# Reordered channel chunks in the convolution layers, with split final stores and a later filter load

A Trainium2 kernel in raw Bass, reviewed for correctness before it was run.

## The reference

~~~python
import numpy as np
import jax
import jax.numpy as jnp
def _softmax(x, axis=-1):
    return jax.nn.softmax(x, axis=axis)
def _gelu(x):
    return jax.nn.gelu(x, approximate=True)
def _silu(x):
    return jax.nn.silu(x)
def _sigmoid(x):
    return jax.nn.sigmoid(x)
def _layernorm(x, axis=-1, eps=1e-05):
    m = jnp.mean(x, axis=axis, keepdims=True)
    v = jnp.var(x, axis=axis, keepdims=True)
    return (x - m) / jnp.sqrt(v + eps)
def _scatter_add(tgt, idx, src, axis=0):
    return tgt.at[idx].add(src)
def _segment_sum(src, seg, n):
    return jax.ops.segment_sum(src, seg, n)
kernel_name = 'mk_conv_preact_d4_conv_nchw2048_r4_1588b6'
def setup_inputs(seed: int=0):
    np.random.seed(seed)
    _w = jnp.asarray
    def _rec_inputs():
        import jax
        import jax.numpy as jnp
        _gk = jax.random.key(seed)
        x = -0.0003929 + 0.9999 * jax.random.normal(jax.random.fold_in(_gk, 1), (4, 512, 16, 32), jnp.float32)
        return x
    x = _rec_inputs()
    def _L0_conv_setup():
        import jax, jax.numpy as jnp
        import numpy as np
        B, T, H, DH = (4, 512, 16, 32)
        D = H * DH
        F = 1024
        E = 8
        TOP_K = 2
        key = jax.random.key(seed)
        ks = jax.random.split(key, 5)
        s_in = 1.0 / np.sqrt(D)
        s_f = 1.0 / np.sqrt(F)
        return {'stm': jax.random.normal(ks[0], (B, T, H, DH), dtype=jnp.float32), 'gate_w': jax.random.normal(ks[1], (E, D), dtype=jnp.float32) * s_in, 'w1': jax.random.normal(ks[2], (E, F, D), dtype=jnp.float32) * s_in, 'w2': jax.random.normal(ks[3], (E, D, F), dtype=jnp.float32) * s_f, 'w3': jax.random.normal(ks[4], (E, F, D), dtype=jnp.float32) * s_in}
    _L0_conv_all = _L0_conv_setup()
    _L0_conv_in = {k: v for k, v in _L0_conv_all.items() if k in ('gate_w', 'w1', 'w2', 'w3')}
    del _L0_conv_all
    def _L1_conv_setup():
        import jax, jax.numpy as jnp
        import numpy as np
        B, L, H, D = (4, 512, 16, 32)
        KERNEL_SIZES = (3, 7, 15)
        C = H * D
        def _causal_dwconv(x_flat, w):
            k = w.shape[-1]
            return jax.lax.conv_general_dilated(x_flat, w, window_strides=(1,), padding=[(k - 1, 0)], dimension_numbers=('NCH', 'OIH', 'NCH'), feature_group_count=x_flat.shape[1])
        key = jax.random.key(seed)
        k0, k1, k2, k3, k4 = jax.random.split(key, 5)
        x = jax.random.normal(k0, (B, L, H, D), dtype=jnp.float32)
        w3 = jax.random.normal(k1, (C, 1, 3), dtype=jnp.float32) * 0.02
        w7 = jax.random.normal(k2, (C, 1, 7), dtype=jnp.float32) * 0.02
        w15 = jax.random.normal(k3, (C, 1, 15), dtype=jnp.float32) * 0.02
        bound = 1.0 / np.sqrt(3 * D)
        w_mix = jax.random.uniform(k4, (D, 3 * D), dtype=jnp.float32, minval=-bound, maxval=bound)
        return {'x': x, 'w3': w3, 'w7': w7, 'w15': w15, 'w_mix': w_mix}
    _L1_conv_all = _L1_conv_setup()
    _L1_conv_in = {k: v for k, v in _L1_conv_all.items() if k in ('w3', 'w7', 'w15', 'w_mix')}
    del _L1_conv_all
    def _L2_conv_setup():
        import jax, jax.numpy as jnp
        import numpy as np
        B, L, H, D = (4, 512, 16, 32)
        KERNEL_SIZES = (3, 7, 15)
        C = H * D
        def _causal_dwconv(x_flat, w):
            k = w.shape[-1]
            return jax.lax.conv_general_dilated(x_flat, w, window_strides=(1,), padding=[(k - 1, 0)], dimension_numbers=('NCH', 'OIH', 'NCH'), feature_group_count=x_flat.shape[1])
        key = jax.random.key(seed)
        k0, k1, k2, k3, k4 = jax.random.split(key, 5)
        x = jax.random.normal(k0, (B, L, H, D), dtype=jnp.float32)
        w3 = jax.random.normal(k1, (C, 1, 3), dtype=jnp.float32) * 0.02
        w7 = jax.random.normal(k2, (C, 1, 7), dtype=jnp.float32) * 0.02
        w15 = jax.random.normal(k3, (C, 1, 15), dtype=jnp.float32) * 0.02
        bound = 1.0 / np.sqrt(3 * D)
        w_mix = jax.random.uniform(k4, (D, 3 * D), dtype=jnp.float32, minval=-bound, maxval=bound)
        return {'x': x, 'w3': w3, 'w7': w7, 'w15': w15, 'w_mix': w_mix}
    _L2_conv_all = _L2_conv_setup()
    _L2_conv_in = {k: v for k, v in _L2_conv_all.items() if k in ('w3', 'w7', 'w15', 'w_mix')}
    del _L2_conv_all
    def _L3_conv_setup():
        import jax, jax.numpy as jnp
        import numpy as np
        B, L, H, D = (4, 512, 16, 32)
        KERNEL_SIZES = (3, 7, 15)
        C = H * D
        def _causal_dwconv(x_flat, w):
            k = w.shape[-1]
            return jax.lax.conv_general_dilated(x_flat, w, window_strides=(1,), padding=[(k - 1, 0)], dimension_numbers=('NCH', 'OIH', 'NCH'), feature_group_count=x_flat.shape[1])
        key = jax.random.key(seed)
        k0, k1, k2, k3, k4 = jax.random.split(key, 5)
        x = jax.random.normal(k0, (B, L, H, D), dtype=jnp.float32)
        w3 = jax.random.normal(k1, (C, 1, 3), dtype=jnp.float32) * 0.02
        w7 = jax.random.normal(k2, (C, 1, 7), dtype=jnp.float32) * 0.02
        w15 = jax.random.normal(k3, (C, 1, 15), dtype=jnp.float32) * 0.02
        bound = 1.0 / np.sqrt(3 * D)
        w_mix = jax.random.uniform(k4, (D, 3 * D), dtype=jnp.float32, minval=-bound, maxval=bound)
        return {'x': x, 'w3': w3, 'w7': w7, 'w15': w15, 'w_mix': w_mix}
    _L3_conv_all = _L3_conv_setup()
    _L3_conv_in = {k: v for k, v in _L3_conv_all.items() if k in ('w3', 'w7', 'w15', 'w_mix')}
    del _L3_conv_all
    return {'x': x, 'L0_conv_gate_w': _L0_conv_in['gate_w'], 'L0_conv_w1': _L0_conv_in['w1'], 'L0_conv_w2': _L0_conv_in['w2'], 'L0_conv_w3': _L0_conv_in['w3'], 'L1_conv_w3': _L1_conv_in['w3'], 'L1_conv_w7': _L1_conv_in['w7'], 'L1_conv_w15': _L1_conv_in['w15'], 'L1_conv_w_mix': _L1_conv_in['w_mix'], 'L2_conv_w3': _L2_conv_in['w3'], 'L2_conv_w7': _L2_conv_in['w7'], 'L2_conv_w15': _L2_conv_in['w15'], 'L2_conv_w_mix': _L2_conv_in['w_mix'], 'L3_conv_w3': _L3_conv_in['w3'], 'L3_conv_w7': _L3_conv_in['w7'], 'L3_conv_w15': _L3_conv_in['w15'], 'L3_conv_w_mix': _L3_conv_in['w_mix']}
def reference(x, L0_conv_gate_w, L0_conv_w1, L0_conv_w2, L0_conv_w3, L1_conv_w3, L1_conv_w7, L1_conv_w15, L1_conv_w_mix, L2_conv_w3, L2_conv_w7, L2_conv_w15, L2_conv_w_mix, L3_conv_w3, L3_conv_w7, L3_conv_w15, L3_conv_w_mix):
    import jax
    import jax.numpy as jnp
    def _L0_conv_ref(stm, gate_w, w1, w2, w3):
        import jax, jax.numpy as jnp
        import numpy as np
        B, T, H, DH = (4, 512, 16, 32)
        D = H * DH
        F = 1024
        E = 8
        TOP_K = 2
        b, t, h, dh = stm.shape
        d = h * dh
        x = stm.reshape(b * t, d)
        logits = x @ gate_w.T
        top_logit, top_idx = jax.lax.top_k(logits, TOP_K)
        gw = jax.nn.softmax(top_logit.astype(jnp.float32), axis=1).astype(x.dtype)
        out = jnp.zeros_like(x)
        n_expert = w1.shape[0]
        for e in range(n_expert):
            we = jnp.sum(jnp.where(top_idx == e, gw, jnp.zeros_like(gw)), axis=1)
            gate = jax.nn.silu(x @ w1[e].T)
            up = x @ w3[e].T
            y = gate * up @ w2[e].T
            out = out + we[:, None] * y
        return out.reshape(b, t, h, dh)
    def _L1_conv_ref(x, w3, w7, w15, w_mix):
        import jax, jax.numpy as jnp
        import numpy as np
        B, L, H, D = (4, 512, 16, 32)
        KERNEL_SIZES = (3, 7, 15)
        C = H * D
        def _causal_dwconv(x_flat, w):
            k = w.shape[-1]
            return jax.lax.conv_general_dilated(x_flat, w, window_strides=(1,), padding=[(k - 1, 0)], dimension_numbers=('NCH', 'OIH', 'NCH'), feature_group_count=x_flat.shape[1])
        b, l, h, d = x.shape
        n_scales = 3
        x_flat = x.reshape(b, l, h * d).transpose(0, 2, 1)
        outs = [_causal_dwconv(x_flat, w) for w in (w3, w7, w15)]
        y = jnp.concatenate(outs, axis=1)
        y = y.reshape(b, h, n_scales * d, l).transpose(0, 3, 1, 2)
        return jnp.einsum('blhm,dm->blhd', y, w_mix)
    def _L2_conv_ref(x, w3, w7, w15, w_mix):
        import jax, jax.numpy as jnp
        import numpy as np
        B, L, H, D = (4, 512, 16, 32)
        KERNEL_SIZES = (3, 7, 15)
        C = H * D
        def _causal_dwconv(x_flat, w):
            k = w.shape[-1]
            return jax.lax.conv_general_dilated(x_flat, w, window_strides=(1,), padding=[(k - 1, 0)], dimension_numbers=('NCH', 'OIH', 'NCH'), feature_group_count=x_flat.shape[1])
        b, l, h, d = x.shape
        n_scales = 3
        x_flat = x.reshape(b, l, h * d).transpose(0, 2, 1)
        outs = [_causal_dwconv(x_flat, w) for w in (w3, w7, w15)]
        y = jnp.concatenate(outs, axis=1)
        y = y.reshape(b, h, n_scales * d, l).transpose(0, 3, 1, 2)
        return jnp.einsum('blhm,dm->blhd', y, w_mix)
    def _L3_conv_ref(x, w3, w7, w15, w_mix):
        import jax, jax.numpy as jnp
        import numpy as np
        B, L, H, D = (4, 512, 16, 32)
        KERNEL_SIZES = (3, 7, 15)
        C = H * D
        def _causal_dwconv(x_flat, w):
            k = w.shape[-1]
            return jax.lax.conv_general_dilated(x_flat, w, window_strides=(1,), padding=[(k - 1, 0)], dimension_numbers=('NCH', 'OIH', 'NCH'), feature_group_count=x_flat.shape[1])
        b, l, h, d = x.shape
        n_scales = 3
        x_flat = x.reshape(b, l, h * d).transpose(0, 2, 1)
        outs = [_causal_dwconv(x_flat, w) for w in (w3, w7, w15)]
        y = jnp.concatenate(outs, axis=1)
        y = y.reshape(b, h, n_scales * d, l).transpose(0, 3, 1, 2)
        return jnp.einsum('blhm,dm->blhd', y, w_mix)
    def _gn(v, G=32, eps=1e-05):
        B_, C_, H_, W_ = v.shape
        g = v.reshape(B_, G, C_ // G, H_, W_)
        m = jnp.mean(g, axis=(2, 3, 4), keepdims=True)
        s = jnp.var(g, axis=(2, 3, 4), keepdims=True)
        return ((g - m) / jnp.sqrt(s + eps)).reshape(v.shape)
    def _ln_c(v, eps=1e-06):
        m = jnp.mean(v, axis=1, keepdims=True)
        s = jnp.var(v, axis=1, keepdims=True)
        return (v - m) / jnp.sqrt(s + eps)
    def _ln_t(v, eps=1e-05):
        m = jnp.mean(v, axis=-1, keepdims=True)
        s = jnp.var(v, axis=-1, keepdims=True)
        return (v - m) / jnp.sqrt(s + eps)
    def _to_tokens(v):
        B_, C_, H_, W_ = v.shape
        return v.reshape(B_, C_, H_ * W_).transpose(0, 2, 1)
    def _from_tokens(t, like):
        B_, C_, H_, W_ = like.shape
        return t.transpose(0, 2, 1).reshape(B_, C_, H_, W_)
    x = x + _L0_conv_ref(_gn(x), L0_conv_gate_w, L0_conv_w1, L0_conv_w2, L0_conv_w3)
    x = x + _L1_conv_ref(_gn(x), L1_conv_w3, L1_conv_w7, L1_conv_w15, L1_conv_w_mix)
    x = x + _L2_conv_ref(_gn(x), L2_conv_w3, L2_conv_w7, L2_conv_w15, L2_conv_w_mix)
    x = x + _L3_conv_ref(_gn(x), L3_conv_w3, L3_conv_w7, L3_conv_w15, L3_conv_w_mix)
    return x
_drawn_inputs = setup_inputs
def setup_inputs(seed=0):
    import zlib
    import numpy as np
    out = dict(_drawn_inputs(seed))
    spreads = {}
    factors = {'L1_conv_w3': 5.098,
     'L1_conv_w7': 3.57,
     'L2_conv_w3': 5.104,
     'L2_conv_w7': 3.575,
     'L3_conv_w3': 5.106,
     'L3_conv_w7': 3.576}
    for name, (base, spread) in spreads.items():
        noise = np.random.default_rng([zlib.crc32(name.encode()), seed]).standard_normal(out[name].shape)
        drawn = base * np.exp(spread * noise) if base else spread * noise
        out[name] = jnp.asarray(drawn.astype(out[name].dtype))
    for name, factor in factors.items():
        out[name] = (out[name] * factor).astype(out[name].dtype)
    return out
~~~

## The kernel before

This version passed the check below.

Parts that the change does not touch are left out, as marked.

~~~python
import concourse.bass as bass
from concourse import mybir
from contextlib import ExitStack
P = 128
BATCH, SEQ, D, F, E = 4, 512, 512, 1024, 8
QUARTERS = SEQ // P
TILES = BATCH * QUARTERS
TOKENS = BATCH * SEQ
TOP_K = 2
KD = D // P
KF = F // P
GROUP = SEQ // 32
GROUP_LANES = GROUP // QUARTERS
EPS = 1e-5
MAX_BLOCKS = (TOP_K * TOKENS + E * (P - 1)) // P
STRIDE = 2
META = 4
ROW = D + META
LOW = -3.0e38
FREE = 1
LAYERS, HEADS, HD = 3, 16, 32
SCALES = (3, 7, 15)
HEAD_IN = len(SCALES) * HD
PHASES = QUARTERS
PAIR = 2
PT = PAIR * QUARTERS
LEAD = 4
CHUNKS = 8
XW = D + 64
def head_place(h):
    start = HEAD_IN * h % D
    if start % P <= P - HEAD_IN:
        return start // P, start % P
    return D // P + (start - 64) // P, (start - 64) % P
def head_taps(h):
    return SCALES[min((HEAD_IN * h + HEAD_IN - 1) // D, 2)]
CHUNK_HEADS = [[h for h in range(HEADS) if head_place(h)[0] == c] for c in range(CHUNKS)]
ORDER = [h for hs in CHUNK_HEADS for h in hs]
MIX_AT, _at = {}, 0
for _h in range(HEADS):
    MIX_AT[_h] = _at
    _at += (head_taps(_h) + 2 * (PHASES - 1)) * HD
MIX_COLS = _at
TAPS = max(SCALES)
MIX_MAX = TAPS * HD
EARLY = 6
def build(nc, x, gate_wT, w13T, w2T, taps, mixT, out):
    f32, f32r, i32, u32 = mybir.dt.float32, mybir.dt.float32r, mybir.dt.int32, mybir.dt.uint32
    ALU, ACT, AX = mybir.AluOpType, mybir.ActivationFunctionType, mybir.AxisListType
    slots_x = nc.dram_tensor("slots_x", [(MAX_BLOCKS + 1 + E) * P, ROW], f32).ap()
    acc = nc.dram_tensor("acc", [TOKENS + P, D], f32).ap()
    with ExitStack() as ctx:
        def sb(name, shape):
            return ctx.enter_context(nc.sbuf_tensor(name, shape, f32))
        ident = sb("ident", [P, P])
        group_mean = sb("group_mean", [P, P])
        taps_sb = sb("taps_sb", [P, LAYERS + 1, HEADS, TAPS])
        mix_sb = sb("mix_sb", [P, LAYERS + 1, 2, HD])
        taps_in = ctx.enter_context(nc.semaphore("taps_in"))
        experts_part(nc, x, gate_wT, w13T, w2T, slots_x, acc, ident, group_mean, taps, mixT, taps_sb, mix_sb, taps_in)
        conv_part(nc, acc, out, ident, group_mean, taps_sb, mix_sb, taps_in)
def wait_apart(eng, semaphore, value, counter):
    eng.wait_ge(semaphore, value)
    eng.sem_inc(counter, 1)
def experts_part(nc, x, gate_wT, w13T, w2T, slots_x, acc, ident, group_mean, taps, mixT, taps_sb, mix_sb, taps_in):
    f32, f32r, i32, u32 = mybir.dt.float32, mybir.dt.float32r, mybir.dt.int32, mybir.dt.uint32
    ALU, ACT, AX = mybir.AluOpType, mybir.ActivationFunctionType, mybir.AxisListType
    x_rows = x.rearrange("b (p q) h w -> b p q (h w)", q=QUARTERS)
    with ExitStack() as ctx:
        def sb(name, shape, dt=f32):
            return ctx.enter_context(nc.sbuf_tensor(name, shape, dt))
        def ps(name, shape):
            return ctx.enter_context(nc.psum_tensor(name, shape, f32))
        def sem(name):
            return ctx.enter_context(nc.semaphore(name))
        w13_raw = sb("w13_raw", [P, KD, 2, F])
# ... lines 77 to 97 left out
        pad_row = y_row[:, :]
        bn = sb("bn", [P, BATCH, QUARTERS, 6])
        mv = sb("mv", [P, BATCH, 2])
        gmv = sb("gmv", [P, BATCH, 2])
        dev = sb("dev", [P, BATCH, 2])
        rstd = sb("rstd", [P, BATCH, 4])
        ids = sb("ids", [P, TILES], i32)
        pad_id = sb("pad_id", [P, 1], i32)
# ... lines 106 to 127 left out
        gate_banks = [gate_ps[:, n, :] for n in range(2)] + [
            hT_ps[:, n * 4:n * 4 + 4, :].rearrange("p k n -> p (k n)") for n in range(2)]
        x_in = [sem(f"x_in{b}") for b in range(BATCH)]
        gate_in = sem("gate_in")
        acc_ready = sem("acc_ready")
# ... lines 133 to 151 left out
        pad_slots_ready = sem("pad_slots_ready")
        pads_in = sem("pads_in")
        rows_ready = sem("rows_ready")
        place_ok = sem("place_ok")
# ... lines 156 to 169 left out
        hT_done = sem("hT_done")
        hT_hi_ok = sem("hT_hi_ok")
        hT_ok = sem("hT_ok")
        down_done = sem("down_done")
        y_ok = sem("y_ok")
        meta_in = sem("meta_in")
        weight_ok = sem("weight_ok")
        w_step = sem("w_step")
        added = sem("added")
        passed = sem("passed")
        block = ctx.enter_context(nc.Block(name="experts"))
        def load_w13(eng, e, k):
            eng.dma_start(w13_raw[:, k], w13T[bass.ds(e, 1), k].rearrange("o p t n -> (o p) t n"))\
               .then_inc(w13_in[k], 16)
        def load_w2(eng, e, half):
            k = slice(half * KF // 2, (half + 1) * KF // 2)
            eng.dma_start(w2_raw[:, k], w2T[bass.ds(e, 1), :, k].rearrange("o p t n -> (o p) t n"))\
               .then_inc(w2_in[half], 16)
        def last_block_of(eng, e):
            return eng.value_load(table[0:1, bass.ds(e, 1)], min_val=0, max_val=MAX_BLOCKS - 1)
        def all_blocks(eng, new_expert, body, after_first):
            def one_expert(e, first, last):
                if not isinstance(e, int):
                    new_expert(e, first)
                body(e, first, True)
                after_first(e, first)
                with eng.If(last > first):
                    with eng.Fori(first + 1, last + 1) as g:
                        body(e, g, False)
            one_expert(0, 0, last_block_of(eng, 0))
            with eng.Fori(1, E) as e:
                one_expert(e, last_block_of(eng, e - 1) + 1, last_block_of(eng, e))
        @block.sync
        def _(sp):
            for b in range(BATCH):
                sp.dma_start(rows[:, b * QUARTERS:(b + 1) * QUARTERS, 0:D], x_rows[b]).then_inc(x_in[b], 16)
            for k in range(KD):
                load_w13(sp, 0, k)
            for half in range(2):
                sp.wait_ge(xT_done, half + 1)
                load_w2(sp, 0, half)
            sp.wait_ge(row_in, 16)
            sp.dma_start(taps_sb[:, 0:LAYERS], taps).then_inc(taps_in, 16)
            sp.dma_start(mix_sb[:, 0:LAYERS], mixT).then_inc(taps_in, 16)
            with sp.Fori(1, E) as e:
                for k in range(KD):
                    sp.wait_ge(w13_ok, (e - 1) * KD + k + 1)
                    load_w13(sp, e, k)
                for half in range(2):
                    sp.wait_ge(w2_ok, (e - 1) * 2 + half + 1)
                    load_w2(sp, e, half)
        @block.gpsimd
        def _(pool):
            steps = [0]
            def step(ins):
                steps[0] += 1
                ins.then_inc(pool_step, 1)
                pool.wait_ge(pool_step, steps[0])
            step(nc.gpsimd.memset(ident[:, :], 0.0))
            step(nc.gpsimd.affine_select(out=ident[:, :], in_=ident[:, :], compare_op=ALU.not_equal, fill=1.0,
                                         base=0, pattern=[[-1, P]], channel_multiplier=1))
            step(nc.gpsimd.memset(group_mean[:, :], 1.0 / GROUP_LANES))
            blocks = group_mean[:, :].rearrange("p (a c) -> p a c", c=GROUP_LANES)
            step(nc.gpsimd.affine_select(out=blocks, in_=blocks, compare_op=ALU.is_ge, fill=0.0, base=0,
                                         pattern=[[-GROUP_LANES, P // GROUP_LANES], [0, GROUP_LANES]],
                                         channel_multiplier=1))
            step(nc.gpsimd.affine_select(out=blocks, in_=blocks, compare_op=ALU.is_ge, fill=0.0,
                                         base=GROUP_LANES - 1,
                                         pattern=[[GROUP_LANES, P // GROUP_LANES], [0, GROUP_LANES]],
                                         channel_multiplier=-1))
            nc.gpsimd.memset(ones, 1.0).then_inc(consts, 1)
            step(nc.gpsimd.memset(before, 1.0))
            step(nc.gpsimd.affine_select(out=before, in_=before, compare_op=ALU.is_ge, fill=0.0,
                                         base=-1, pattern=[[1, P]], channel_multiplier=-1))
            step(nc.gpsimd.memset(pad_row, 0.0))
            step(nc.gpsimd.memset(pad_row[:, D + 1:D + 2], -1.0))
            step(nc.gpsimd.iota(pad_id[:, :], pattern=[[0, 1]], base=TOKENS, channel_multiplier=1))
            step(nc.gpsimd.tensor_copy(pad_row[:, D:D + 1].bitcast(i32), pad_id[:, :]))
            step(nc.gpsimd.iota(ids[:, :].rearrange("p (b q) -> p b q", q=QUARTERS),
                                pattern=[[SEQ, BATCH], [1, QUARTERS]], base=0, channel_multiplier=QUARTERS))
            step(nc.gpsimd.iota(rev[:, :], pattern=[[-1, E]], base=E, channel_multiplier=0,
                                allow_small_or_imprecise_dtypes=True))
            step(nc.gpsimd.iota(thresholds[:, :], pattern=[[P, TILES - 1]], base=P, channel_multiplier=0,
                                allow_small_or_imprecise_dtypes=True))
            step(nc.gpsimd.iota(slot_row, pattern=[[1, P]], base=0, channel_multiplier=0,
# ... lines 255 to 271 left out
            def pad(e):
                pool.indirect_dma_start(
                    out=slots_x[:, :], out_offset=bass.IndirectOffsetOnAxis(pad_slot_id[:, e:e + 1].bitcast(u32), 0),
                    in_=pad_row, in_offset=None).then_inc(pads_in, 16)
            pool.wait_ge(pad_slots_ready, 1)
            for e in range(3):
                pad(e)
            pool.wait_ge(scattered, 16 * TOP_K * TILES)
            pool.wait_ge(pads_in, 16 * 3)
            pool.dma_start(block_row[:, :], slots_x[2 * P:3 * P, 0:D]).then_inc(row_in, 16)
            for e in range(3, E + 1):
                pad(e)
            pool.wait_ge(pads_in, 16 * (E + 1))
            pool.wait_ge(acc_ready, 32)
            def add_block(g):
                wait_apart(pool, y_ok, g + 1 + FREE, passed)
                pool.indirect_dma_start(
                    out=acc[:, :], out_offset=bass.IndirectOffsetOnAxis(meta[:, 0:1].bitcast(u32), 0),
# ... lines 290 to 316 left out
        def _(act):
# ... lines 318 to 347 left out
            def split_w2(e, g0):
                if not isinstance(e, int):
                    act.wait_ge(down_done, g0 + FREE)
                for half in range(2):
                    act.wait_ge(w2_in[half], 16 * (e + 1))
# ... lines 353 to 357 left out
            def hT_high(g):
                act.wait_ge(hT_done, g + 1)
                act.wait_ge(down_done, g + FREE)
                nc.scalar.activation(hT_hi[:, :, :], hT_ps[:, :, :], ACT.Copy).then_inc(hT_hi_ok, 1)
            def weigh_y(g):
                act.wait_ge(down_done, g + 1 + FREE)
                act.wait_ge(weight_ok, g + 1)
                nc.scalar.activation(y_row[:, 0:D], y_ps[:, :], ACT.Copy, scale=weight[:, :]).then_inc(y_ok, 1)
# ... lines 366 to 384 left out
        def _(dve):
# ... lines 386 to 424 left out
            dve.wait_ge(consts, 2)
            dve.wait_ge(logits, BATCH)
            step(nc.vector.tensor_copy(lg[:, :, :].rearrange("p i e -> p (i e)"), y_ps[:, 0:TILES * E]))
            def pick(source, top, which, onehot):
# ... lines 429 to 481 left out
            def block_1_and_pads():
# ... lines 483 to 495 left out
                nc.vector.tensor_copy(pad_slot_id[:, :], pad_slot[:, 0, :]).then_inc(pad_slots_ready, 1)
            def split_w13(e, g0, chunks=range(KD)):
                for k in chunks:
                    dve.wait_ge(w13_hi_ok, KD * e + (k + 1))
# ... lines 500 to 532 left out
        def _(pe):
# ... lines 534 to 541 left out
            def transpose_batch(b):
                pe.wait_ge(normed, b + 1)
                for k in range(KD):
                    if b:
                        pe.wait_ge(gxT_sb, KD * (b - 1) + k + 1)
                    for q in range(QUARTERS):
                        last = nc.tensor.transpose(gate_banks[k][:, q * P:(q + 1) * P],
                                                   rows[:, b * QUARTERS + q, k * P:(k + 1) * P], ident[:, :])
                    last.then_inc(gxT_ps, 1)
            def gate_product(b):
                if b:
                    pe.wait_ge(logits_T_ok, b)
                for k in range(KD):
                    pe.wait_ge(gxT_sb, KD * b + k + 1)
                    last = nc.tensor.matmul(xT_ps[0:E, :], gate_sb[:, k, :], gate_xT[:, b % 2, k, :],
                                            start=(k == 0), stop=(k == KD - 1))
                last.then_inc(gate_done, 1)
            def transpose_logits(b):
                pe.wait_ge(logits_T_ok, b + 1)
                for q in range(QUARTERS):
                    i = b * QUARTERS + q
                    last = nc.tensor.transpose(y_ps[:, i * E:(i + 1) * E], logits_T[:, b % 2, q * P:(q + 1) * P], ident[0:E, 0:E])
                last.then_inc(logits, 1)
            group_means(0)
            group_deviation(0)
# ... lines 567 to 585 left out
            end_0, first_1, end_1 = (
                pe.value_load(table[0:1, E + n:E + n + 1], min_val=0, max_val=TILES // STRIDE) for n in range(3))
            def gather(g, begin, end):
                pe.wait_ge(place_ok, g + 1)
                if g:
# ... lines 591 to 607 left out
            def next_rows(g):
                pe.wait_ge(row_in, 16 * g)
                for k in range(KD):
                    last = nc.tensor.transpose(xT_ps[:, k * P:(k + 1) * P], block_row[:, k * P:(k + 1) * P], ident[:, :])
                last.then_inc(xT_done, 1)
            def down(g, w2_count):
                pe.wait_ge(y_ok, g + FREE)
                pe.wait_ge(w2_ok, w2_count)
                pe.wait_ge(hT_hi_ok, g + 1)
# ... lines 617 to 620 left out
                for k in range(KF):
                    last = nc.tensor.matmul(y_ps[:, :], hT_lo[:, k, :], w2_hi[:, k, :], start=False, stop=(k == KF - 1))
                last.then_inc(down_done, 1)
            def body(e, g, first):
                pe.wait_ge(xT_ok, g + 1)
                for k in range(KD):
                    pe.wait_ge(w13_ok, KD * e + (k + 1))
                    for a, b in ((xT_hi, w13_hi), (xT_hi, w13_lo), (xT_lo, w13_hi)):
                        for t, o in ((0, gate_ps), (1, up_ps)):
                            for n in range(2):
                                last = nc.tensor.matmul(o[:, n, :], a[:, k, :], b[:, k, t, n * 512:(n + 1) * 512],
                                                        start=(k == 0 and a is xT_hi and b is w13_hi),
                                                        stop=(k == KD - 1 and a is xT_lo))
                    last.then_inc(up_done, 1)
                if isinstance(g, int):
                    gather(1, first_1, end_1)
                else:
                    next_rows(g)
                if not isinstance(g, int):
                    down(g - 1, 2 * e if first else 2 * e + 2)
                pe.wait_ge(hidden_ok, g + 1)
                for k in range(KF):
                    last = nc.tensor.transpose(hT_ps[:, k, :], hidden[:, k * P:(k + 1) * P], ident[:, :])
                last.then_inc(hT_done, 1)
            pe.wait_ge(table_ready, 1)
            gather(0, None, end_0)
            all_blocks(pe, lambda e, g: None, body, lambda e, g: None)
            down(last_block_of(pe, E - 1), 2 * E)
def conv_part(nc, acc, out, ident, group_mean, taps_sb, mix_sb, taps_in):
    f32, f32r = mybir.dt.float32, mybir.dt.float32r
    ALU, ACT = mybir.AluOpType, mybir.ActivationFunctionType
    acc_rows = acc[0:TOKENS, :].rearrange("(b p q) n -> b p q n", p=P, q=QUARTERS)
    out_rows = out.rearrange("b (p q) h w -> b p q (h w)", q=QUARTERS)
    STATS, CENTRED, ROOTED, FIRST_CHUNK, NORM_STEPS = 10, 13, 14, 17, 21
    with ExitStack() as ctx:
        def sb(name, shape, dt=f32):
            return ctx.enter_context(nc.sbuf_tensor(name, shape, dt))
        def ps(name, shape):
            return ctx.enter_context(nc.psum_tensor(name, shape, f32))
        def sem(name):
            return ctx.enter_context(nc.semaphore(name))
        tokens = sb("tokens", [P, TILES, D])
        norm = sb("norm", [P, PT, XW])
        ch_hi = [sb(f"ch_hi{i}", [P, PAIR, QUARTERS, LEAD + P], f32r) for i in range(2)]
        ch_lo = [sb(f"ch_lo{i}", [P, PAIR, QUARTERS, LEAD + P], f32r) for i in range(2)]
        mix_hi = sb("mix_hi", [P, MIX_COLS], f32r)
        mix_lo = sb("mix_lo", [P, MIX_COLS], f32r)
        product = [sb(f"product{i}", [P, MIX_MAX]) for i in range(4)]
        mixed = sb("mixed", [P, 2, PAIR * P])
        bn = sb("bn_c", [P, PAIR, QUARTERS, 6])
        mv = sb("mv_c", [P, PAIR, 2])
        gmv = sb("gmv_c", [P, PAIR, 2])
        dev = sb("dev_c", [P, PAIR])
        dev2 = sb("dev2_c", [P, PAIR])
        var = sb("var_c", [P, PAIR])
        std = sb("std_c", [P, PAIR])
        rstd = sb("rstd_c", [P, PAIR])
        chT_ps = ps("chT_ps", [P, PT, P])
        mixed_ps = [ps(f"mixed_ps{i}", [P, 512]) for i in range(2)]
        back_ps = ps("back_ps", [P, 2, PAIR, P])
        stat_ps = ps("stat_ps", [P, 512])
        stat2_ps = ps("stat2_ps", [P, 512])
        half_in = [sem(f"half_in{i}") for i in range(2 * PAIR)]
        rest_in = sem("rest_in")
        zeroed = sem("zeroed")
        norm_step = sem("norm_step")
        stat_done = sem("stat_done")
        root_ok = sem("root_ok")
        chT_done = sem("chT_done")
        ch_hi_ok = sem("ch_hi_ok")
        ch_ok = sem("ch_ok")
        head_done = sem("head_done")
        mixed_ok = sem("mixed_ok")
        back_done = sem("back_done")
        summed = sem("summed")
        product_ok = sem("product_ok")
        mix_hi_ok = sem("mix_hi_ok")
        mix_ok = sem("mix_ok")
        stored = sem("stored")
        passed = sem("passed_c")
        block = ctx.enter_context(nc.Block(name="convolutions"))
        def middle(t, h):
            at = MIX_AT[h] + (PHASES - 1) * HD
            return t[:, at:at + head_taps(h) * HD]
        @block.sync
        def _(sp):
            for n in range(2 * PAIR):
                b, q = n // 2, n % 2 * 2
                sp.dma_start(tokens[:, 2 * n:2 * n + 2, :], acc_rows[b, :, q:q + 2]).then_inc(half_in[n], 16)
            for b in range(PAIR, BATCH):
                sp.dma_start(tokens[:, b * QUARTERS:(b + 1) * QUARTERS, :], acc_rows[b]).then_inc(rest_in, 16)
            for pair in range(2):
                sp.wait_ge(summed, CHUNKS * (2 * (LAYERS - 1) + pair + 1) + FREE)
                for b in range(pair * PAIR, (pair + 1) * PAIR):
                    sp.dma_start(out_rows[b], tokens[:, b * QUARTERS:(b + 1) * QUARTERS, :]).then_inc(stored, 16)
            sp.wait_ge(stored, 16 * BATCH)
        @block.gpsimd
        def _(pool):
            for i in range(2):
                nc.gpsimd.memset(ch_hi[i][:, :, :, 0:LEAD].bitcast(f32), 0.0).then_inc(zeroed, 1)
                nc.gpsimd.memset(ch_lo[i][:, :, :, 0:LEAD].bitcast(f32), 0.0).then_inc(zeroed, 1)
            for h in ORDER:
                for t in (mix_hi, mix_lo):
                    k = head_taps(h)
                    for at in (MIX_AT[h], MIX_AT[h] + (PHASES - 1 + k) * HD):
                        nc.gpsimd.memset(t[:, at:at + (PHASES - 1) * HD].bitcast(f32), 0.0).then_inc(zeroed, 1)
        def layers(eng, stage):
            with eng.Fori(0, LAYERS) as l:
                for pair in range(2):
                    stage(l, pair)
        @block.scalar
        def _(act):
            def root(s):
                act.wait_ge(norm_step, NORM_STEPS * s + ROOTED)
                nc.scalar.activation(std[:, :], var[:, :], ACT.Sqrt).then_inc(root_ok, 1)
            def high(s, c):
                act.wait_ge(chT_done, CHUNKS * s + (c + 1))
                nc.scalar.activation(ch_hi[c % 2][:, :, :, LEAD:].rearrange("p b q n -> p (b q) n"),
                                     chT_ps[:, :, :], ACT.Copy).then_inc(ch_hi_ok, 1)
            def mix_high(l, o):
                h = ORDER[o]
                act.wait_ge(product_ok, HEADS * l + (o + 1))
                nc.scalar.activation(middle(mix_hi, h), product[o % 4][:, 0:head_taps(h) * HD], ACT.Copy).then_inc(mix_hi_ok, 1)
            def evacuate(s, o):
                act.wait_ge(head_done, HEADS * s + (o + 1) + FREE)
                act.wait_ge(back_done, CHUNKS * s + o // 2 + FREE)
                nc.scalar.activation(mixed[:, o % 2, :], mixed_ps[o % 2][:, 0:PAIR * P], ACT.Copy).then_inc(mixed_ok, 1)
            def stage(l, pair):
                s = 2 * l + pair
                for c in range(CHUNKS):
                    if c < CHUNKS - 1:
                        act.wait_ge(head_done, HEADS * s + 2 * c + FREE)
                        high(s, c + 1)
                    if c == 6:
                        root(s + 1)
                    evacuate(s, 2 * c)
                    if c == CHUNKS - 1:
                        high(s + 1, 0)
                    evacuate(s, 2 * c + 1)
                    if pair == 1 and c >= 1:
                        with act.If(l < LAYERS - 1):
                            mix_high(l + 1, 2 * c - 2)
                            mix_high(l + 1, 2 * c - 1)
                if pair == 1:
                    with act.If(l < LAYERS - 1):
                        mix_high(l + 1, HEADS - 2)
                        mix_high(l + 1, HEADS - 1)
# ... lines 768 to 776 left out
        def _(dve):
            def stats(s, pair, b):
                for q in range(QUARTERS):
                    if s is None and q % 2 == 0:
                        dve.wait_ge(half_in[2 * b + q // 2], 16)
                    nc.vector.bn_stats(bn[:, b, q, :], tokens[:, pair * PT + b * QUARTERS + q, :]).then_inc(norm_step, 1)
            def aggregate(s):
                wait_apart(dve, norm_step, NORM_STEPS * s + 8, passed)
                for b in range(PAIR):
                    nc.vector.bn_aggr(mv[:, b, :], bn[:, b, :, :].rearrange("p q s -> p (q s)")).then_inc(norm_step, 1)
            def deviate(s):
# ... lines 788 to 793 left out
            def variance(s):
                dve.wait_ge(stat_done, 2 * s + 2)
                nc.vector.scalar_tensor_tensor(var[:, :], stat2_ps[:, 0:2], EPS, gmv[:, :, 1], ALU.add, ALU.add).then_inc(norm_step, 1)
            def normalise(s, pair):
                dve.wait_ge(root_ok, s + 1)
                nc.vector.reciprocal(rstd[:, :], std[:, :]).then_inc(norm_step, 1)
                dve.wait_ge(norm_step, NORM_STEPS * s + 15)
                dve.wait_ge(chT_done, CHUNKS * s)
                for at, n in ((0, P), (P, D - P), (D, XW - D)):
                    for b in range(PAIR):
# ... lines 804 to 808 left out
            def low(s, c):
                dve.wait_ge(ch_hi_ok, CHUNKS * s + (c + 1))
                nc.vector.tensor_tensor(ch_lo[c % 2][:, :, :, LEAD:].rearrange("p b q n -> p (b q) n"), chT_ps[:, :, :],
                                        ch_hi[c % 2][:, :, :, LEAD:].rearrange("p b q n -> p (b q) n").bitcast(f32),
                                        ALU.subtract).then_inc(ch_ok, 1)
            def add_back(s, pair, c):
                dve.wait_ge(back_done, CHUNKS * s + (c + 1) + FREE)
                for j, h in enumerate(CHUNK_HEADS[c]):
                    t = tokens[:, pair * PT:(pair + 1) * PT, h * HD:(h + 1) * HD]
                    ins = nc.vector.tensor_tensor(t, t, back_ps[:, j, :, :].rearrange("p b (q d) -> p (b q) d", d=HD), ALU.add)
                ins.then_inc(summed, 1)
            def mix_product(l, o):
                h = ORDER[o]
                k = head_taps(h)
                row0 = head_place(h)[1]
                if isinstance(l, int):
                    if o >= 4:
                        dve.wait_ge(mix_ok, HEADS * l + o - 3)
                else:
                    dve.wait_ge(mix_ok, HEADS * l + (o - 3))
                lt = slice(l, l + 1) if isinstance(l, int) else bass.ds(l, 1)
                a = taps_sb[:, lt, h, 0:k].rearrange("p o k -> p (o k)")[:, :, None].to_broadcast([P, k, HD])
                b = mix_sb[:, lt, row0 // 32, :].to_broadcast([P, k, HD])
                nc.vector.tensor_tensor(product[o % 4][:, 0:k * HD].rearrange("p (k d) -> p k d", d=HD), a, b,
                                        ALU.mult).then_inc(product_ok, 1)
            def mix_low(l, o):
                h = ORDER[o]
                dve.wait_ge(mix_hi_ok, HEADS * l + (o + 1))
                nc.vector.tensor_tensor(middle(mix_lo, h), product[o % 4][:, 0:head_taps(h) * HD],
                                        middle(mix_hi, h).bitcast(f32), ALU.subtract).then_inc(mix_ok, 1)
            def stage(l, pair):
                s = 2 * l + pair
                for c in range(CHUNKS):
                    if c == 6:
                        variance(s + 1)
                    if c < CHUNKS - 1:
                        low(s, c + 1)
                    else:
                        low(s + 1, 0)
                    if c == 6:
                        normalise(s + 1, 1 - pair)
                    if c:
                        add_back(s, pair, c - 1)
                    elif pair:
                        add_back(s - 1, 0, CHUNKS - 1)
                    if c < 2:
                        dve.wait_ge(summed, CHUNKS * s + FREE)
                        stats(s + 1, 1 - pair, c)
                    if c == 2:
                        aggregate(s + 1)
                    if c == 4:
                        deviate(s + 1)
                    if pair == 1 and c >= 1:
                        with dve.If(l < LAYERS - 1):
                            mix_product(l + 1, 2 * c - 2)
                            mix_product(l + 1, 2 * c - 1)
                            if c >= 2:
                                mix_low(l + 1, 2 * c - 4)
                                mix_low(l + 1, 2 * c - 3)
                if pair == 1:
                    add_back(s, pair, CHUNKS - 1)
                    with dve.If(l < LAYERS - 1):
                        mix_product(l + 1, HEADS - 2)
                        mix_product(l + 1, HEADS - 1)
                        for o in range(HEADS - 4, HEADS):
                            mix_low(l + 1, o)
            dve.sem_inc(summed, FREE)
            dve.wait_ge(taps_in, 32)
            for o in range(EARLY):
                mix_product(0, o)
                if o >= 3:
                    mix_low(0, o - 3)
            for b in range(PAIR):
                stats(None, 0, b)
            aggregate(0)
            mix_low(0, EARLY - 3)
            deviate(0)
            mix_low(0, EARLY - 2)
            variance(0)
            mix_low(0, EARLY - 1)
            normalise(0, 0)
            low(0, 0)
            for o in range(EARLY, HEADS):
                mix_product(0, o)
                if o >= EARLY + 2:
                    mix_low(0, o - 2)
            mix_low(0, HEADS - 2)
            mix_low(0, HEADS - 1)
            dve.wait_ge(rest_in, 16 * PAIR)
            layers(dve, stage)
        @block.tensor
        def _(pe):
            def mean_over_groups(s, second):
                pe.wait_ge(norm_step, NORM_STEPS * s + (CENTRED if second else STATS))
                if second:
                    ins = nc.tensor.matmul(stat2_ps[:, 0:PAIR], group_mean[:, :], dev2[:, :], start=True, stop=True)
                else:
                    ins = nc.tensor.matmul(stat_ps[:, 0:2 * PAIR], group_mean[:, :], mv[:, :, :].rearrange("p b s -> p (b s)"), start=True, stop=True)
                ins.then_inc(stat_done, 1)
            def transpose_chunk(c):
                at = c * P if c < D // P else (c - D // P) * P + 64
                for i in range(PT):
                    last = nc.tensor.transpose(chT_ps[:, i, :], norm[:, i, at:at + P], ident[:, :])
                last.then_inc(chT_done, 1)
            def head(l, s, o):
                h = ORDER[o]
                k, c = head_taps(h), o // 2
                pe.wait_ge(mix_ok, HEADS * l + (o + 1))
                pe.wait_ge(mixed_ok, HEADS * s + (o + 1))
                res = mixed_ps[o % 2][:, 0:PAIR * P].rearrange("p (b n) -> p b n", b=PAIR)
                shifts = range(-(k - 1), PHASES)
                for r in shifts:
                    a, q = r // PHASES, r % PHASES
                    at = MIX_AT[h] + (PHASES - 1 - r) * HD
                    for w, x in ((mix_hi, ch_hi), (mix_hi, ch_lo), (mix_lo, ch_hi)):
                        last = nc.tensor.matmul(res, w[:, at:at + P], x[c % 2][:, :, q, LEAD + a:LEAD + a + P],
                                                start=(r == shifts[0] and w is mix_hi and x is ch_hi),
                                                stop=(r == shifts[-1] and w is mix_lo))
                last.then_inc(head_done, 1)
            def back(s, c):
                pe.wait_ge(summed, CHUNKS * s + c + FREE)
                pe.wait_ge(mixed_ok, HEADS * s + (2 * c + 4))
                for j in range(2):
                    for b in range(PAIR):
                        last = nc.tensor.transpose(back_ps[:, j, b, :], mixed[:, j, b * P:(b + 1) * P], ident[:, :])
                last.then_inc(back_done, 1)
            def stage(l, pair):
                s = 2 * l + pair
                for c in range(CHUNKS):
                    pe.wait_ge(ch_ok, CHUNKS * s + (c + 1))
                    if c == 0:
                        pe.wait_ge(norm_step, NORM_STEPS * (s + 1))
                    if c < CHUNKS - 1:
                        transpose_chunk(c + 1)
                    head(l, s, 2 * c)
                    if c:
                        back(s, c - 1)
                    elif pair:
                        back(s - 1, CHUNKS - 1)
                    if c == 3:
                        mean_over_groups(s + 1, False)
                    if c == 5:
                        mean_over_groups(s + 1, True)
                    if c == CHUNKS - 1:
                        pe.wait_ge(norm_step, NORM_STEPS * (s + 1) + FIRST_CHUNK)
                        transpose_chunk(0)
                    head(l, s, 2 * c + 1)
                if pair:
                    back(s, CHUNKS - 1)
            pe.sem_inc(head_done, FREE)
            pe.sem_inc(back_done, FREE)
            mean_over_groups(0, False)
            mean_over_groups(0, True)
# ... lines 962 to 965 left out
_OUT = (BATCH, SEQ, 16, 32)
def kernel(**inputs):
# ... lines 968 to 974 left out
    gate_wT = a["L0_conv_gate_w"].T.reshape(KD, P, E).transpose(1, 0, 2)
    taps = np.zeros((P, LAYERS, HEADS, TAPS), np.float32)
    mixT = np.zeros((P, LAYERS, 2, HD), np.float32)
    for l in range(LAYERS):
        filters = [a[f"L{l + 1}_conv_w{k}"] for k in SCALES]
        for v in range(2):
            mixT[32 * v:32 * v + HEAD_IN, l, v, :] = a[f"L{l + 1}_conv_w_mix"].T
        for h in range(HEADS):
            row0 = head_place(h)[1]
            for m in range(HEAD_IN):
                scale, channel = divmod(HEAD_IN * h + m, D)
                taps[row0 + m, l, h, 0:SCALES[scale]] = filters[scale][channel, 0, ::-1]
    arrays = {"x": a["x"], "gate_wT": gate_wT, "w13T": w13T, "w2T": w2T, "taps": taps, "mixT": mixT}
    arrays = {f"in_{k}": np.ascontiguousarray(v) for k, v in arrays.items()}
    nc = bacc.Bacc("TRN2", target_bir_lowering=False, num_devices=1)
    args = [nc.dram_tensor(k, v.shape, mybir.dt.from_np(v.dtype), kind="ExternalInput").ap() for k, v in arrays.items()]
    out = nc.dram_tensor("out", _OUT, mybir.dt.float32, kind="ExternalOutput").ap()
    build(nc, *args, out)
    return run_bass_kernel_spmd(nc, [arrays], core_ids=[0]).results[0]["out"]
~~~

## The change

The eight channel chunks are now taken in an order given by a table of start columns, so that the last two chunks hold heads 4, 15, 9 and 14, whose output columns form three short runs. The final store of the second pair of batches can then begin two chunks before the end: the columns of the first six chunks go out while the last two are still computed, and only the late runs remain. In the expert part, the load of the convolution filters is held back until all pad rows have been scattered, which keeps those transfers out of the way of the first expert blocks.

~~~diff
--- before.py
+++ after.py
@@ -24,15 +24,16 @@
 PHASES = QUARTERS
 PAIR = 2
 PT = PAIR * QUARTERS
 LEAD = 4
-CHUNKS = 8
+CHUNK_STARTS = [0, 128, 256, 64, 192, 448, 384, 320]
+CHUNKS = len(CHUNK_STARTS)
+LATE_RUNS = [(128, 160), (288, 320), (448, 512)]
 XW = D + 64
 def head_place(h):
     start = HEAD_IN * h % D
-    if start % P <= P - HEAD_IN:
-        return start // P, start % P
-    return D // P + (start - 64) // P, (start - 64) % P
+    begin = start // P * P if start % P <= P - HEAD_IN else (start - 64) // P * P + 64
+    return CHUNK_STARTS.index(begin), start - begin
 def head_taps(h):
     return SCALES[min((HEAD_IN * h + HEAD_IN - 1) // D, 2)]
 CHUNK_HEADS = [[h for h in range(HEADS) if head_place(h)[0] == c] for c in range(CHUNKS)]
 ORDER = [h for hs in CHUNK_HEADS for h in hs]
@@ -208,8 +209,9 @@
             for half in range(2):
                 sp.wait_ge(xT_done, half + 1)
                 load_w2(sp, 0, half)
             sp.wait_ge(row_in, 16)
+            sp.wait_ge(pads_in, 16 * (E + 1))
             sp.dma_start(taps_sb[:, 0:LAYERS], taps).then_inc(taps_in, 16)
             sp.dma_start(mix_sb[:, 0:LAYERS], mixT).then_inc(taps_in, 16)
             with sp.Fori(1, E) as e:
                 for k in range(KD):
@@ -708,13 +710,20 @@
                 b, q = n // 2, n % 2 * 2
                 sp.dma_start(tokens[:, 2 * n:2 * n + 2, :], acc_rows[b, :, q:q + 2]).then_inc(half_in[n], 16)
             for b in range(PAIR, BATCH):
                 sp.dma_start(tokens[:, b * QUARTERS:(b + 1) * QUARTERS, :], acc_rows[b]).then_inc(rest_in, 16)
-            for pair in range(2):
-                sp.wait_ge(summed, CHUNKS * (2 * (LAYERS - 1) + pair + 1) + FREE)
-                for b in range(pair * PAIR, (pair + 1) * PAIR):
-                    sp.dma_start(out_rows[b], tokens[:, b * QUARTERS:(b + 1) * QUARTERS, :]).then_inc(stored, 16)
-            sp.wait_ge(stored, 16 * BATCH)
+            last = CHUNKS * (2 * LAYERS - 1) + FREE
+            sp.wait_ge(summed, last)
+            for b in range(PAIR):
+                sp.dma_start(out_rows[b], tokens[:, b * QUARTERS:(b + 1) * QUARTERS, :]).then_inc(stored, 16)
+            early_runs = [(begin, end) for begin, end in zip([0] + [r[1] for r in LATE_RUNS], [r[0] for r in LATE_RUNS])]
+            for chunks, runs in ((CHUNKS - 2, early_runs), (CHUNKS, LATE_RUNS)):
+                sp.wait_ge(summed, last + chunks)
+                for b in range(PAIR, BATCH):
+                    for begin, end in runs:
+                        sp.dma_start(out_rows[b, :, :, begin:end],
+                                     tokens[:, b * QUARTERS:(b + 1) * QUARTERS, begin:end]).then_inc(stored, 16)
+            sp.wait_ge(stored, 16 * (PAIR + PAIR * 2 * len(LATE_RUNS)))
         @block.gpsimd
         def _(pool):
             for i in range(2):
                 nc.gpsimd.memset(ch_hi[i][:, :, :, 0:LEAD].bitcast(f32), 0.0).then_inc(zeroed, 1)
@@ -905,9 +914,9 @@
                 else:
                     ins = nc.tensor.matmul(stat_ps[:, 0:2 * PAIR], group_mean[:, :], mv[:, :, :].rearrange("p b s -> p (b s)"), start=True, stop=True)
                 ins.then_inc(stat_done, 1)
             def transpose_chunk(c):
-                at = c * P if c < D // P else (c - D // P) * P + 64
+                at = CHUNK_STARTS[c]
                 for i in range(PT):
                     last = nc.tensor.transpose(chT_ps[:, i, :], norm[:, i, at:at + P], ident[:, :])
                 last.then_inc(chT_done, 1)
             def head(l, s, o):
~~~

## The check

The check is the build for the chip, then a run in the instruction-level simulator with its race detector on. The run must end, and the outputs must be finite and agree with the reference within bounds. The ways it can end:

A. it passes
B. a data race: two accesses to the same memory (SBUF, PSUM or DRAM) that nothing orders, a PSUM bank conflict among them
C. a semaphore race: a wait that different increments can meet, or an increment or clear that is not ordered with a wait and can change what the wait sees
D. deadlock or hang: instructions wait on each other for ever, whether the build finds the cycle, the simulator stops, or the run times out
E. NaN or inf turns up in an output or on the way
F. wrong values: finite, but they differ from the reference by more than the check allows
G. a read of memory that was never written or still holds another tile's data, or an access out of bounds
H. the build refuses the kernel: no space, an operand or instruction that the hardware rules do not allow, or a check of the builder such as low-precision accumulation
I. the chip stops the program with an error

## The review, before the run

**Chunk geometry.** The start columns `96*h % 512` for heads 0 to 15 are 0, 96, 192, 288, 384, 480, 64, 160, 256, 352, 448, 32, 128, 224, 320, 416. The new `head_place` gives these chunks:
- 0 (start 0): heads 0, 11
- 1 (128): 7, 12
- 2 (256): 3, 8
- 3 (64): 1, 6
- 4 (192): 2, 13
- 5 (448): 5, 10
- 6 (384): 4, 15
- 7 (320): 9, 14

Each chunk has exactly two heads, as `2 * c`, `o // 2` and `back_ps[:, j]` require. Every `begin` is in `CHUNK_STARTS`, so `index` cannot raise. The row offset stays 0 or 32 for the same heads, so `taps`, `mixT` and `row0 // 32` are unaffected. `at = CHUNK_STARTS[c]` matches `begin`, and 448 + 128 = 576 = `XW`, so the widest read stays inside `norm`.

**`norm`.** PE transposes chunk 0 after `FIRST_CHUNK`, when only columns 0 to 127 are written, and chunk 0 still starts at 0. Later chunks follow `pe.wait_ge(norm_step, NORM_STEPS * (s + 1))`, which covers the wrapped columns as well. Moving the chunk at 448 from place 7 to place 5 is therefore safe. DVE overwrites `norm` only after `dve.wait_ge(chT_done, CHUNKS * s)`, which counts all eight transposes whatever their order.

**Mixing weights and products.** `MIX_AT` is keyed by head and each head reads only its own region. The reuse waits on `mix_ok`, `mix_hi_ok`, `product_ok` and `head_done` count positions in `ORDER`. `mix_high(l + 1, 2c - 2)` still follows `evacuate(s, 2c + 1)`, hence the last use of that head in the layer. The order of the zeroing memsets changes but their number does not. The lines that wait for `zeroed` are not shown, and this matters only if one of them waits for a partial count.

**Final stores, counts.** `summed` starts at 1 and DVE adds one per `add_back`, in order of stage and chunk. After chunk c of stage s it is 1 + 8s + c + 1.
- The wait for 41 means that stages 0 to 4 are finished, so pair 0 is final.
- The wait for 47 means that chunks 0 to 5 of stage 5 are finished: heads 0–3, 5–8 and 10–13. The early runs are (0,128), (160,288) and (320,448), exactly those heads.
- The wait for 49 is the last value reached. The late runs are heads 4, 9, 14 and 15.

Together the runs cover 0 to 512 without overlap. `stored` receives 2 + 6 + 6 = 14 increments of 16, and the wait is 16·(2 + 2·2·3) = 224.

**Final stores, concurrency.** This place deserves the least trust. The early transfers read `tokens` for batches 2 and 3 while DVE still writes columns 128–160, 288–320 and 448–512 of the same tiles. The bytes are disjoint but interleaved, so only a detector that works with bounding ranges would object. The version that passed already has such a pair: PE reads `norm[:, i, 0:P]` while DVE writes columns `P:D` of the same tiles, with nothing ordering the two. The separate transfers into `out` are likewise interleaved in DRAM but disjoint. No later DVE instruction writes `tokens`; the extra statistics and normalisation for stage 6 only read pair 0.

**`pads_in` in the expert part.** Pool issues three pads, waits for 48, issues the `row_in` transfer, then six more pads, and itself waits for 144. SP now waits for the same total, 16·9. No shown increment goes past it, and only the sum of all nine transfers meets it. Between `row_in` and the last pad, Pool waits for nothing that SP does later, so there is no cycle. The following `Fori` only starts later. `taps_in` still reaches 32 before DVE uses the filters.

**Build and numerics.** The store slices have three dimensions with a contiguous last one, in fp32, and the smallest run is 128 bytes, which costs speed only. The arithmetic per head is the same as before.

A 93%, B 3%, C 1%, D 1%, E 0%, F 1%, G 0%, H 1%, I 0%

Forecast: A

## The result

The version passed the check.

## Which parts matter

Each of these was run through the same check:

- the change without its part at lines 212 to 212 (from `sp.dma_start(taps_sb[:, 0:LAYERS], taps).then_inc(taps_in, 16)`) of the kernel before: passed the check
- the change without its part at lines 712 to 716 (from `for pair in range(2):`) of the kernel before: passed the check

## Why

The version passed, and so did two runs with a part left out. One lacked the added `pads_in` wait and one lacked the split stores. They bound what each part is needed for; the reasons below are read from the code.

**The new order.** `CHUNK_STARTS` holds the same eight start columns as before in another sequence. `head_place` and `transpose_chunk` both read that table, so a head's place and the columns PE transposes for it cannot disagree. Each place holds two heads, as `head(l, s, 2 * c)` and `back_ps[:, j]` need. Row offsets stay 0 or 32.

Place 0 still starts at column 0. This matters because PE transposes it after `pe.wait_ge(norm_step, NORM_STEPS * (s + 1) + FIRST_CHUNK)`, when only the first 128 columns are promised. With a table beginning with another start, PE could have read columns that DVE had not yet rewritten (not run). The other seven follow the wait for all of `NORM_STEPS`, so moving the wrapped chunk at 448 to place 5 is safe. The run without the split stores shows that the new order also works with the old stores. No run keeps the old order beside the new stores.

**The early store.** This is the riskiest place, because the transfers read `tokens` while DVE still adds into the same tiles. `summed` starts at `FREE`, which is 1, and rises by one per `add_back`, in order. `last` is 8·5 + 1 = 41, when stages 0 to 4 are done and the first pair is final. `last + CHUNKS - 2` is 47, when places 0 to 5 of the final stage are done.

Places 6 and 7 hold heads 4, 15, 9 and 14: columns 128–160, 480–512, 288–320 and 448–480. Those are exactly `LATE_RUNS`. The early runs are the complement, so the remaining DVE writes touch none of the bytes the early transfers read. The last wait, for 49, equals the highest count reached.

`LATE_RUNS` is written by hand and must agree with the last two entries of the order. In the old order the last two places held heads 9, 14, 5 and 10. Columns 160–192 and 320–352 would then have gone out in the early runs before the final add into them: a race, or stale values (not run).

**The completion count.** Two stores for the first pair and six in each of two groups make 14, and 16·14 = 224 is what `stored` waits for. Leaving the old 16·4 could have let SP pass with transfers still in flight (not run).

**The filter load.** `sp.wait_ge(pads_in, 16 * (E + 1))` waits for 144. Pool issues three pads, waits for 48, issues the `row_in` transfer, issues six more pads and waits for 144. SP's wait stands after its wait on `row_in`. Between the `row_in` transfer and the last pad, no line of Pool's shown code waits for anything SP does later, so no cycle forms. 144 needs all nine transfers. A total above 48 and below 144 at that point could have been met by different subsets of the last six (not run). The run without this wait passed, so the check does not need it; it affects when the load starts.

**What is not settled.** The reordering itself was never left out. No timing is shown, so whether either part saves time is unknown.

## On a chip

The late stores write runs of 128 and 256 bytes per row into `out`, and SP does not wait for the early stores to finish before issuing them. The Trainium skill, "DMA: Bandwidth & Descriptors", says that below 512 bytes the DMA engines do a read-modify-write; it does not say whether neighbouring bytes are involved, and nothing shown runs this on a chip. The speed of the short runs and of the delayed filter load is also open.

## The review in hindsight

The forecast of A was right. The deciding step was listing the heads of each place from `96*h % 512`, then setting them beside the `summed` values 41, 47 and 49 and beside `LATE_RUNS`. That showed the early transfers and the remaining adds to be disjoint. The count of 224 and the `pads_in` order closed the other two changed places.

The doubt about interleaved ranges was closed with a pair already present in the passing version, PE reading the first columns of `norm` while DVE writes the rest. That pair is PE against DVE rather than DMA against DVE, so it was strong support rather than proof; the pass confirmed it.

One phrase went too far: the smallest run being 128 bytes "costs speed only". The simulator agreed on values, but the DMA page mentions read-modify-write below 512 bytes, and the early and late stores into neighbouring columns of `out` have no wait on completion between them. For the chip, that sentence should have stayed open.

## What to carry to other kernels

When a store is split so that part of it leaves before the producer has finished, write out which columns the producer still owes at each awaited count, and check that no range stored after that count touches them and that all the ranges together cover the output exactly once. If the ranges are written by hand while the order comes from a table, check the two against each other. Recount the completion total whenever the number of transfers changes. When chunks are reordered, look for a place that was special, such as a first chunk read before its tile is fully written, and check that it keeps its position.
